# Retention: the half-tile state now carries the running state, and the query product is split by token half

A Trainium2 kernel in raw Bass, reviewed for correctness before it was run.

## The reference

~~~python
import numpy as np
import jax
import jax.numpy as jnp
def _softmax(x, axis=-1):
    return jax.nn.softmax(x, axis=axis)
def _gelu(x):
    return jax.nn.gelu(x, approximate=True)
def _silu(x):
    return jax.nn.silu(x)
def _sigmoid(x):
    return jax.nn.sigmoid(x)
def _layernorm(x, axis=-1, eps=1e-05):
    m = jnp.mean(x, axis=axis, keepdims=True)
    v = jnp.var(x, axis=axis, keepdims=True)
    return (x - m) / jnp.sqrt(v + eps)
def _scatter_add(tgt, idx, src, axis=0):
    return tgt.at[idx].add(src)
def _segment_sum(src, seg, n):
    return jax.ops.segment_sum(src, seg, n)
kernel_name = 'mk_seq_preln_d1_jaxref_r8_6217fe'
def setup_inputs(seed: int=0):
    np.random.seed(seed)
    _w = jnp.asarray
    def _L0_attn_setup():
        import jax, jax.numpy as jnp
        import numpy as np
        D_MODEL = 128
        N_LAYERS = 2
        N_HEADS = 16
        HEAD_DIM = D_MODEL // N_HEADS
        D_FFN = 4 * D_MODEL
        B, L = (4, 128)
        def layer_norm(x, g, b, eps=1e-05):
            mu = jnp.mean(x, axis=-1, keepdims=True)
            var = jnp.var(x, axis=-1, keepdims=True)
            return (x - mu) * jax.lax.rsqrt(var + eps) * g + b
        def make_decay(length):
            gamma = 1.0 - 2.0 ** (-5.0 - jnp.arange(N_HEADS, dtype=jnp.float32))
            n = jnp.arange(length, dtype=jnp.float32)[:, None]
            m = jnp.arange(length, dtype=jnp.float32)[None, :]
            diff = n - m
            pow_ = gamma[:, None, None] ** diff[None]
            return jnp.where(diff[None] >= 0, pow_, 0.0)
        def _forward(x, proj_w, proj_b, reto_w, reto_b, ln1_g, ln1_b, ln2_g, ln2_b, ffn1_w, ffn1_b, ffn2_w, ffn2_b, lnf_g, lnf_b):
            Bx, Lx, _ = x.shape
            D = make_decay(Lx)
            for i in range(N_LAYERS):
                ln_x = layer_norm(x, ln1_g[i], ln1_b[i])
                p = ln_x @ proj_w[i] + proj_b[i]
                q, k, v, xo = jnp.split(p, 4, axis=-1)
                q = q.reshape(Bx, Lx, N_HEADS, HEAD_DIM).transpose(0, 2, 1, 3)
                k = k.reshape(Bx, Lx, N_HEADS, HEAD_DIM).transpose(0, 2, 1, 3)
                v = v.reshape(Bx, Lx, N_HEADS, HEAD_DIM).transpose(0, 2, 1, 3)
                scores = jnp.einsum('bhld,bhmd->bhlm', q, k) * D[None]
                ret = jnp.einsum('bhlm,bhmd->bhld', scores, v)
                ret = ret.transpose(0, 2, 1, 3).reshape(Bx, Lx, D_MODEL)
                ret = ret * jax.nn.silu(xo)
                ret = ret @ reto_w[i] + reto_b[i]
                x = x + ret
                h = layer_norm(x, ln2_g[i], ln2_b[i])
                h = jax.nn.gelu(h @ ffn1_w[i] + ffn1_b[i], approximate=False) @ ffn2_w[i] + ffn2_b[i]
                x = x + h
            return layer_norm(x, lnf_g, lnf_b)
        key = jax.random.key(seed)
        ks = jax.random.split(key, 16)
        s = 0.02
        inp = {'x': jax.random.normal(ks[0], (B, L, D_MODEL), jnp.float32), 'proj_w': jax.random.normal(ks[1], (N_LAYERS, D_MODEL, 4 * D_MODEL), jnp.float32) * s, 'proj_b': jnp.zeros((N_LAYERS, 4 * D_MODEL), jnp.float32), 'reto_w': jax.random.normal(ks[2], (N_LAYERS, D_MODEL, D_MODEL), jnp.float32) * s, 'reto_b': jnp.zeros((N_LAYERS, D_MODEL), jnp.float32), 'ln1_g': jnp.ones((N_LAYERS, D_MODEL), jnp.float32), 'ln1_b': jnp.zeros((N_LAYERS, D_MODEL), jnp.float32), 'ln2_g': jnp.ones((N_LAYERS, D_MODEL), jnp.float32), 'ln2_b': jnp.zeros((N_LAYERS, D_MODEL), jnp.float32), 'ffn1_w': jax.random.normal(ks[3], (N_LAYERS, D_MODEL, D_FFN), jnp.float32) * s, 'ffn1_b': jnp.zeros((N_LAYERS, D_FFN), jnp.float32), 'ffn2_w': jax.random.normal(ks[4], (N_LAYERS, D_FFN, D_MODEL), jnp.float32) * s, 'ffn2_b': jnp.zeros((N_LAYERS, D_MODEL), jnp.float32), 'lnf_g': jnp.ones((D_MODEL,), jnp.float32), 'lnf_b': jnp.zeros((D_MODEL,), jnp.float32)}
        return inp
    _L0_attn_in = _L0_attn_setup()
    def _L0_ffn_setup():
        import jax, jax.numpy as jnp
        import numpy as np
        MAX_VAL = 100.0
        key = jax.random.key(seed)
        k1, k2, k3 = jax.random.split(key, 3)
        B, S, D_IN, D_OUT = (4, 1024, 128, 128)
        x = jax.random.normal(k1, (B, S, D_IN), dtype=jnp.float32)
        weights = jax.random.normal(k2, (D_OUT, D_IN), dtype=jnp.float32)
        scale = jnp.ones((D_OUT,), dtype=jnp.float32)
        bias = jax.random.normal(k3, (D_OUT,), dtype=jnp.float32)
        return {'x': x, 'weights': weights, 'scale': scale, 'bias': bias}
    _L0_ffn_in = _L0_ffn_setup()
    _d = {'L0_attn_x': _L0_attn_in['x'], 'L0_attn_proj_w': _L0_attn_in['proj_w'], 'L0_attn_proj_b': _L0_attn_in['proj_b'], 'L0_attn_reto_w': _L0_attn_in['reto_w'], 'L0_attn_reto_b': _L0_attn_in['reto_b'], 'L0_attn_ln1_g': _L0_attn_in['ln1_g'], 'L0_attn_ln1_b': _L0_attn_in['ln1_b'], 'L0_attn_ln2_g': _L0_attn_in['ln2_g'], 'L0_attn_ln2_b': _L0_attn_in['ln2_b'], 'L0_attn_ffn1_w': _L0_attn_in['ffn1_w'], 'L0_attn_ffn1_b': _L0_attn_in['ffn1_b'], 'L0_attn_ffn2_w': _L0_attn_in['ffn2_w'], 'L0_attn_ffn2_b': _L0_attn_in['ffn2_b'], 'L0_attn_lnf_g': _L0_attn_in['lnf_g'], 'L0_attn_lnf_b': _L0_attn_in['lnf_b'], 'L0_ffn_weights': _L0_ffn_in['weights'], 'L0_ffn_scale': _L0_ffn_in['scale'], 'L0_ffn_bias': _L0_ffn_in['bias']}
    _x0 = _d['L0_attn_x']
    _d['L0_attn_x'] = jax.random.normal(jax.random.fold_in(jax.random.key(seed), 1), (8, 1024, 128), dtype=_x0.dtype)
    del _x0
    return _d
def reference(L0_attn_x, L0_attn_proj_w, L0_attn_proj_b, L0_attn_reto_w, L0_attn_reto_b, L0_attn_ln1_g, L0_attn_ln1_b, L0_attn_ln2_g, L0_attn_ln2_b, L0_attn_ffn1_w, L0_attn_ffn1_b, L0_attn_ffn2_w, L0_attn_ffn2_b, L0_attn_lnf_g, L0_attn_lnf_b, L0_ffn_weights, L0_ffn_scale, L0_ffn_bias):
    def _L0_attn_ref(x, proj_w, proj_b, reto_w, reto_b, ln1_g, ln1_b, ln2_g, ln2_b, ffn1_w, ffn1_b, ffn2_w, ffn2_b, lnf_g, lnf_b):
        import jax, jax.numpy as jnp
        import numpy as np
        D_MODEL = 128
        N_LAYERS = 2
        N_HEADS = 16
        HEAD_DIM = D_MODEL // N_HEADS
        D_FFN = 4 * D_MODEL
        B, L = (4, 128)
        def layer_norm(x, g, b, eps=1e-05):
            mu = jnp.mean(x, axis=-1, keepdims=True)
            var = jnp.var(x, axis=-1, keepdims=True)
            return (x - mu) * jax.lax.rsqrt(var + eps) * g + b
        def make_decay(length):
            gamma = 1.0 - 2.0 ** (-5.0 - jnp.arange(N_HEADS, dtype=jnp.float32))
            n = jnp.arange(length, dtype=jnp.float32)[:, None]
            m = jnp.arange(length, dtype=jnp.float32)[None, :]
            diff = n - m
            pow_ = gamma[:, None, None] ** diff[None]
            return jnp.where(diff[None] >= 0, pow_, 0.0)
        def _forward(x, proj_w, proj_b, reto_w, reto_b, ln1_g, ln1_b, ln2_g, ln2_b, ffn1_w, ffn1_b, ffn2_w, ffn2_b, lnf_g, lnf_b):
            Bx, Lx, _ = x.shape
            D = make_decay(Lx)
            for i in range(N_LAYERS):
                ln_x = layer_norm(x, ln1_g[i], ln1_b[i])
                p = ln_x @ proj_w[i] + proj_b[i]
                q, k, v, xo = jnp.split(p, 4, axis=-1)
                q = q.reshape(Bx, Lx, N_HEADS, HEAD_DIM).transpose(0, 2, 1, 3)
                k = k.reshape(Bx, Lx, N_HEADS, HEAD_DIM).transpose(0, 2, 1, 3)
                v = v.reshape(Bx, Lx, N_HEADS, HEAD_DIM).transpose(0, 2, 1, 3)
                scores = jnp.einsum('bhld,bhmd->bhlm', q, k) * D[None]
                ret = jnp.einsum('bhlm,bhmd->bhld', scores, v)
                ret = ret.transpose(0, 2, 1, 3).reshape(Bx, Lx, D_MODEL)
                ret = ret * jax.nn.silu(xo)
                ret = ret @ reto_w[i] + reto_b[i]
                x = x + ret
                h = layer_norm(x, ln2_g[i], ln2_b[i])
                h = jax.nn.gelu(h @ ffn1_w[i] + ffn1_b[i], approximate=False) @ ffn2_w[i] + ffn2_b[i]
                x = x + h
            return layer_norm(x, lnf_g, lnf_b)
        return _forward(x, proj_w, proj_b, reto_w, reto_b, ln1_g, ln1_b, ln2_g, ln2_b, ffn1_w, ffn1_b, ffn2_w, ffn2_b, lnf_g, lnf_b)
    def _L0_ffn_ref(x, weights, scale, bias):
        import jax, jax.numpy as jnp
        import numpy as np
        MAX_VAL = 100.0
        w = (weights >= 0.0).astype(x.dtype) * 2.0 - 1.0
        y = jnp.einsum('bsi,oi->bso', x, w)
        y = y * scale + bias
        y = jnp.clip(y, -MAX_VAL, MAX_VAL)
        return y
    x = L0_attn_x
    x = x + _L0_attn_ref(_layernorm(x, axis=-1), L0_attn_proj_w, L0_attn_proj_b, L0_attn_reto_w, L0_attn_reto_b, L0_attn_ln1_g, L0_attn_ln1_b, L0_attn_ln2_g, L0_attn_ln2_b, L0_attn_ffn1_w, L0_attn_ffn1_b, L0_attn_ffn2_w, L0_attn_ffn2_b, L0_attn_lnf_g, L0_attn_lnf_b)
    x = x + _L0_ffn_ref(_layernorm(x, axis=-1), L0_ffn_weights, L0_ffn_scale, L0_ffn_bias)
    return x
_drawn_inputs = setup_inputs
def setup_inputs(seed=0):
    import zlib
    import numpy as np
    out = dict(_drawn_inputs(seed))
    spreads = {'L0_attn_proj_b': (0.0, 0.1),
     'L0_attn_reto_b': (0.0, 0.1),
     'L0_attn_ln1_g': (1.0, 0.576),
     'L0_attn_ln1_b': (0.0, 0.336),
     'L0_attn_ln2_g': (1.0, 0.6),
     'L0_attn_ln2_b': (0.0, 0.8),
     'L0_attn_ffn1_b': (0.0, 0.479),
     'L0_attn_ffn2_b': (0.0, 0.1),
     'L0_attn_lnf_g': (1.0, 0.2),
     'L0_attn_lnf_b': (0.0, 0.1),
     'L0_ffn_scale': (1.0, 0.2)}
    factors = {}
    for name, (base, spread) in spreads.items():
        noise = np.random.default_rng([zlib.crc32(name.encode()), seed]).standard_normal(out[name].shape)
        drawn = base * np.exp(spread * noise) if base else spread * noise
        out[name] = jnp.asarray(drawn.astype(out[name].dtype))
    for name, factor in factors.items():
        out[name] = (out[name] * factor).astype(out[name].dtype)
    return out
~~~

## The kernel before

This version passed the check below.

Parts that the change does not touch are left out, as marked.

~~~python
from contextlib import ExitStack
import numpy as np
import concourse.bass as bass
from concourse import mybir
P = 128
BATCH, LENGTH, WIDTH = 8, 1024, 128
HEADS, LAYERS, HIDDEN = 16, 2, 512
DH = WIDTH // HEADS
STREAMS = 2
TILES = BATCH // STREAMS
GROUP = TILES * P
STEPS = LENGTH // P
CHUNK = 32
CHUNKS = P // CHUNK
QUAD = 4
OUTS = 4
HC = HIDDEN // P
EPS = 1e-5
CLIP = 100.0
PHASES = 2 * LAYERS
HALVES = 2
HALF = P // HALVES
PAIR = 2
DEPTH = [HALF - c % (CHUNKS // HALVES) * CHUNK for c in range(CHUNKS)]
S_AT = [QUAD * sum(DEPTH[:c]) for c in range(CHUNKS)]
S_HALF = QUAD * sum(DEPTH) // HALVES
COL_G1, COL_B1, COL_G2, COL_B2 = 0, 2, 4, 6
COL_PB = 8
COL_F1B = COL_PB + LAYERS * OUTS
COLS = COL_F1B + LAYERS * HC
ROW_RB, ROW_F2B, ROW_LG, ROW_LB, ROW_SC, ROW_BI = 0, 2, 4, 5, 6, 7
ROWS = 8
C_DQ, C_DK, C_SM, C_BM, C_ID, C_CM = 0, P, 2 * P, 3 * P, 4 * P, 5 * P
C_JM = C_CM + S_HALF
CONSTS = C_JM + QUAD
F32 = mybir.dt.float32
F32R = mybir.dt.float32r
ALU = mybir.AluOpType
ACT = mybir.ActivationFunctionType
# ... lines 40 to 66 left out
def retention_ffn(nc, x, columns, rows, consts, proj_w, reto_w, ffn1_w, ffn2_w, sign_w, out):
    x_v = x.rearrange("(s j) (t p) d -> s t p j d", s=STREAMS, p=P)
    out_v = out.rearrange("(s j) (t p) d -> s t p j d", s=STREAMS, p=P)
    with ExitStack() as ctx:
        def sb(name, shape, dt=F32):
            return ctx.enter_context(nc.sbuf_tensor(name, shape, dt))
        def bank(name):
            return ctx.enter_context(nc.psum_tensor(name, [P, GROUP], F32))
        def sem(name):
            return ctx.enter_context(nc.semaphore(name))
        col = sb("col", [P, COLS])
        row = sb("row", [P, ROWS, WIDTH])
        con = sb("con", [P, CONSTS])
        wp = sb("wp", [P, LAYERS, OUTS * P])
        wp_g = sb("wp_g", [P, LAYERS, OUTS * P])
# ... lines 82 to 86 left out
        w1_l = sb("w1_l", [P, LAYERS, HIDDEN], F32R)
        w2 = sb("w2", [P, LAYERS, HC, WIDTH])
        wo_in = sb("wo_in", [P, LAYERS, WIDTH])
        wo = sb("wo", [P, LAYERS, WIDTH])
        ws_in = sb("ws_in", [P, WIDTH])
        ws_ge = sb("ws_ge", [P, WIDTH])
        ws = sb("ws", [P, WIDTH])
        pbias = sb("pbias", [P, LAYERS * OUTS])
        hbias = sb("hbias", [P, LAYERS])
        f1bias = sb("f1bias", [P, LAYERS * HC])
        xin = [sb(f"xin{s}", [P, TILES, WIDTH]) for s in range(STREAMS)]
        X = [sb(f"X{s}", [P, TILES, WIDTH]) for s in range(STREAMS)]
        XO = [sb(f"XO{s}", [P, TILES, WIDTH]) for s in range(STREAMS)]
        XRB = [sb(f"XRB{s}", [P, TILES, WIDTH]) for s in range(STREAMS)]
        OUT = [sb(f"OUT{s}", [P, TILES, WIDTH]) for s in range(STREAMS)]
        idle, held = sb("idle", [P, TILES // PAIR]), sb("held", [P, 1])
        st1, st2, st3, st4 = (sb(f"st{n}", [P, TILES, 6]) for n in range(1, 5))
        mv1, mv2, mv3, mv4 = (sb(f"mv{n}", [P, TILES, 2]) for n in range(1, 5))
        X0_PART = 1
        vv1, rs1 = sb("vv1", [P, 2, TILES]), sb("rs1", [P, 2, TILES])
        vv2, vv3, vv4, rs2, rs3, rs4 = (sb(n, [P, TILES]) for n in ("vv2", "vv3", "vv4", "rs2", "rs3", "rs4"))
        power = sb("power", [P, TILES])
        Z1, Z2, Z4 = (sb(f"Z{n}", [P, TILES, WIDTH]) for n in (1, 2, 4))
        z1_h, z2_h, z1_l, z2_l = (sb(n, [P, GROUP], F32R) for n in ("z1_h", "z2_h", "z1_l", "z2_l"))
        z4_t = sb("z4_t", [P, GROUP])
        Y3, YG, YS, YB, YC = (sb(n, [P, TILES, WIDTH]) for n in ("Y3", "YG", "YS", "YB", "YC"))
        U3 = [sb(f"U3{s}", [P, TILES, WIDTH]) for s in range(STREAMS)]
        q_in, k_in, v_in, xo_in, th = (sb(n, [P, TILES, P]) for n in ("q_in", "k_in", "v_in", "xo_in", "th"))
        qd = sb("qd", [P, TILES, P])
        qx = sb("qx", [P, QUAD, TILES, P])
        kx = sb("kx", [P, TILES * CHUNKS, QUAD, CHUNK])
        kt = sb("kt", [P, TILES, WIDTH])
        vt = sb("vt", [P, TILES, WIDTH])
        vh = sb("vh", [P, TILES, WIDTH])
        vx = sb("vx", [P, TILES, CHUNKS, QUAD, CHUNK])
        S = [sb(f"S{n}", [P, HALVES * S_HALF]) for n in range(2)]
        gate = sb("gate", [P, TILES, P])
        gated = sb("gated", [P, TILES, P])
        state = sb("state", [P, LAYERS, STREAMS, TILES, WIDTH])
        state_sum = sb("state_sum", [P, TILES, WIDTH])
        half_state = sb("half_state", [P, TILES, WIDTH])
        hid = sb("hid", [P, HC, TILES, P])
        R = [bank(f"R{n}") for n in range(3)]
        RET = bank("RET")
        M = bank("M")
        F = [bank(f"F{n}") for n in range(2)]
        F2 = bank("F2")
        first_params, params = sem("first_params"), sem("params")
        x_in = [sem(f"x_in{s}") for s in range(STREAMS)]
        stored = [sem(f"stored{s}") for s in range(STREAMS)]
        zeroed = sem("zeroed")
        prep = sem("prep")
        prep_pe = sem("prep_pe")
        prep_dve = sem("prep_dve")
        prep_pool = sem("prep_pool")
        rs0_ok = sem("rs0_ok")
        rs1_ok, rs2_ok, rs3_ok, rs4_ok = (sem(f"rs{n}_ok") for n in range(1, 5))
        ln1, z1_ok, z1_t, z1_hok, z1_lok = (sem(n) for n in ("ln1", "z1_ok", "z1_t", "z1_hok", "z1_lok"))
        ln2, z2_ok, z2_t, z2_hok, z2_lok = (sem(n) for n in ("ln2", "z2_ok", "z2_t", "z2_hok", "z2_lok"))
        projected, proj_out = sem("projected"), sem("proj_out")
        kt_ok, qd_ok, kx_act, kx_dve, qx_ok, x0_ok = (
            sem(n) for n in ("kt_ok", "qd_ok", "kx_act", "kx_dve", "qx_ok", "x0_ok"))
        tm_t, vt_ok, vh_ok, vx_ok = sem("tm_t"), sem("vt_ok"), sem("vh_ok"), sem("vx_ok")
        scored, masked, ret_done = sem("scored"), sem("masked"), sem("ret_done")
        half_summed, half_ok = sem("half_summed"), sem("half_ok")
        summed, sum_out, state_ok = sem("summed"), sem("sum_out"), sem("state_ok")
        gate_ok, gated_ok, reto_done, res1 = (sem(n) for n in ("gate_ok", "gated_ok", "reto_done", "res1"))
        xb1, xb2 = sem("xb1"), sem("xb2")
        ffn1_done, gelu_ok, ffn2_done, res2 = (sem(n) for n in ("ffn1_done", "gelu_ok", "ffn2_done", "res2"))
        ln3, y3_ok, yg_ok, u3_ok, ln4, z4_ok, z4_tt, z4_tok = (
            sem(n) for n in ("ln3", "y3_ok", "yg_ok", "u3_ok", "ln4", "z4_ok", "z4_tt", "z4_tok"))
        signed, ys_ok, yb_ok, yc_ok, out_ok, xrb_ok = (
            sem(n) for n in ("signed", "ys_ok", "yb_ok", "yc_ok", "out_ok", "xrb_ok"))
        ident = con[:, C_ID:C_ID + P]
        FIRST_PARAMS_IN = 16 * 3
        PARAMS_IN = 16 * 5
        PREP_W, PREP_B, PREP_ALL = 1, 3, 10
        PREP_POOL = 2 * 3
        IDENTITY = ACT.Identity
        KX_DVE = 2
        def over_tiles(ap):
            return ap.unsqueeze(1).to_broadcast([P, TILES, ap.shape[-1]])
        def run(eng, play):
            play(Turn(0, -1), True, False, None, None, None)
            for c in range(PHASES):
                play(Turn(0, c), True, True, Turn(0, 2) if c == 3 else None, None, None)
            def turns(i, count):
                for c in range(PHASES):
                    play(Turn(i, c), c < count, True, *(
                        (None, Turn(i, -2), None), (Turn(i, -1), None, Turn(i, -2)),
                        (None, Turn(i, -1), None), (Turn(i, 2), None, Turn(i, -1)))[c])
# ... lines 178 to 180 left out
            turns(last, PHASES - 1)
            play(Turn(last, PHASES), False, False, Turn(last, 3), Turn(last, 2), None)
            play(Turn(last, PHASES + 1), False, False, None, Turn(last, 3), Turn(last, 2))
            play(Turn(last, PHASES + 2), False, False, None, None, Turn(last, 3))
        block = ctx.enter_context(nc.Block())
        @block.sync
        def _(sp):
            sp.dma_start(xin[0][:, :, :], x_v[0, 0]).then_inc(x_in[0], 16)
            sp.dma_start(con[:, :], consts).then_inc(first_params, 16)
            sp.dma_start(wo_in[:, :, :], reto_w.rearrange("l p n -> p l n")).then_inc(params, 16)
            sp.dma_start(ws_in[:, :], sign_w).then_inc(params, 16)
# ... lines 192 to 209 left out
            for s in range(STREAMS):
                sp.wait_ge(stored[s], 16 * (STEPS + 1))
        @block.tensor
        def _(pe):
            def bias(at, w, c):
                return nc.tensor.matmul(F[0][:, at:at + 1], w, col[:, c:c + 1],
                                        start=True, stop=True, skip_group_check=True)
            def other_biases():
                pe.wait_ge(params, PARAMS_IN)
# ... lines 219 to 223 left out
                mm.then_inc(prep_pe, 1)
            def high_passes(dst, w_h, w_l, z_h):
                nc.tensor.matmul(dst, w_h, z_h, start=True, stop=False)
                nc.tensor.matmul(dst, w_l, z_h, start=False, stop=False)
            def low_pass(dst, w_h, z_l):
                return nc.tensor.matmul(dst, w_h, z_l, start=False, stop=True)
            def transposes(dst, src, tiles=range(TILES)):
                for t in tiles:
                    last = nc.tensor.transpose(dst[:, t * P:(t + 1) * P], src[:, t, :], ident)
# ... lines 233 to 252 left out
            def play(s, has_r, has_f, fin, lst, tail):
                r, f = s.after(1), s
                st, ly, fly = r.stream, r.layer, f.layer
                def by_token():
                    pe.wait_ge(proj_out, r.count(OUTS, 2))
# ... lines 258 to 280 left out
                def whole_sums():
                    pe.wait_ge(kt_ok, r.count(1, 1))
                    pe.wait_ge(vt_ok, r.count(1, 1))
                    for t in range(TILES):
                        mm = nc.tensor.matmul(R[2][:, t * P:(t + 1) * P], kt[:, t, :], vt[:, t, :],
                                              start=True, stop=True, skip_group_check=True)
                    mm.then_inc(summed, 1)
                def half_sums():
# ... lines 289 to 293 left out
                    for t in range(TILES):
                        mm = nc.tensor.matmul(M[:, t * P:(t + 1) * P], kt[:, t, :], vh[:, t, :],
                                              start=True, stop=True, skip_group_check=True)
                    mm.then_inc(half_summed, 1)
                def z4_transposes():
                    pe.wait_ge(z4_ok, tail.group(1, 1))
                    if has_f:
                        pe.wait_ge(res1, f.count(2, 2))
                    else:
                        pe.wait_ge(res1, PHASES * STEPS * 2)
                        pe.wait_ge(ys_ok, tail.group(1, 0))
                    transposes(M, Z4).then_inc(z4_tt, 1)
                def last_product():
                    pe.wait_ge(z4_tok, tail.group(1, 1))
                    for t in range(TILES):
                        mm = nc.tensor.matmul(M[:, t * P:(t + 1) * P], z4_t[:, t * P:(t + 1) * P], ws[:, :],
                                              start=True, stop=True, skip_group_check=True)
                    mm.then_inc(signed, 1)
                def scores(t, halves=range(HALVES)):
                    for h in halves:
                        n = HALVES * t + h
                        if n == 0:
                            pe.wait_ge(qx_ok, r.count(1, 1))
                            pe.wait_ge(kx_act, r.count(1, 1))
                            pe.wait_ge(kx_dve, r.count(1, 1))
                            pe.wait_ge(proj_out, r.count(OUTS, 4))
                        elif n == 1:
                            pe.wait_ge(kt_ok, r.count(1, 1))
                        elif n == 2:
                            pe.wait_ge(sum_out, r.count(1, 1))
                        else:
                            pe.wait_ge(masked, r.count(HALVES * TILES, n - 2))
                        for c in range(h * CHUNKS // HALVES, (h + 1) * CHUNKS // HALVES):
                            at, w = S_AT[c] - h * S_HALF, DEPTH[c]
                            mm = nc.tensor.matmul(
                                R[n % 3][:, at:at + QUAD * w].rearrange("p (g n) -> p g n", g=QUAD),
                                kx[:, t * CHUNKS + c, :, :], qx[:, :, t, c * CHUNK:c * CHUNK + w],
                                start=True, stop=True, skip_group_check=True)
                        mm.then_inc(scored, 1)
                def retention(t):
                    if t == 0:
                        if r.past():
                            pe.wait_ge(res1, r.count(2, 0))
                        if r.past(PHASES):
                            pe.wait_ge(state_ok, r.count(1, 1 - PHASES))
                        pe.wait_ge(vx_ok, r.count(1, 1))
                        pe.wait_ge(half_ok, r.count(1, 1))
                        pe.wait_ge(qd_ok, r.count(1, 1))
                    pe.wait_ge(masked, r.count(HALVES * TILES, HALVES * (t + 1)))
                    dst = M if t == TILES - 1 else RET
                    nc.tensor.matmul(dst[:, t * P:(t + 1) * P], state[:, ly, st, t, :], qd[:, t, :],
                                     start=True, stop=False, skip_group_check=True)
                    nc.tensor.matmul(dst[:, t * P + HALF:(t + 1) * P], half_state[:, t, :], qd[:, t, HALF:P],
                                     start=False, stop=False, skip_group_check=True)
                    for c in range(CHUNKS):
                        w = DEPTH[c]
                        for g in range(QUAD):
                            at = S_AT[c] + g * w
                            mm = nc.tensor.matmul(
                                dst[g * CHUNK:(g + 1) * CHUNK, t * P + c * CHUNK:t * P + c * CHUNK + w],
                                vx[:, t, c, g, :], S[t % 2][:, at:at + w],
                                start=False, stop=(c == CHUNKS - 1), skip_group_check=True)
                    mm.then_inc(ret_done, 1)
                def ffn2(t):
                    if t == 0:
                        pe.wait_ge(gelu_ok, f.count(HC, HC))
                        pe.wait_ge(z2_lok, f.count(1, 1))
                    for c in range(HC):
                        mm = nc.tensor.matmul(F2[:, t * P:(t + 1) * P], hid[:, c, t, :], w2[:, fly, c, :],
                                              start=(c == 0), stop=(c == HC - 1), skip_group_check=True)
                    if t == TILES - 1:
                        mm.then_inc(ffn2_done, 1)
                def output_projection():
                    for h, dst in enumerate((RET, M)):
                        pe.wait_ge(gated_ok, r.count(2, h + 1))
                        for t in range(h * PAIR, (h + 1) * PAIR):
                            mm = nc.tensor.matmul(dst[:, t * P:(t + 1) * P], gated[:, t, :], wo[:, ly, :],
                                                  start=True, stop=True, skip_group_check=True)
                        mm.then_inc(reto_done, 1)
                if has_r:
                    project(r, 1)
                    project(r, 2)
                if tail is not None:
                    z4_transposes()
                if has_r:
                    by_token()
                    project(r, 3)
                if tail is not None:
                    last_product()
                if has_r:
                    whole_sums()
                if has_f:
                    z2_transposes()
# ... lines 387 to 430 left out
        def _(act):
            def high_part(dst, src):
                return nc.scalar.activation(dst, src, ACT.Copy)
            def z1_high(r):
                act.wait_ge(z1_t, r.count(1, 1))
                if r.past():
                    act.wait_ge(projected, r.count(OUTS, 0))
                high_part(z1_h[:, :], F[1][:, :]).then_inc(z1_hok, 1)
            def by_tile(ap):
                return ap.rearrange("p (t n) -> p t n", t=TILES)
            def projection(r, n):
                act.wait_ge(projected, r.count(OUTS, n + 1))
                at = r.layer * OUTS + n
                src = by_tile(R[n % 3][:, :])
                ins = nc.scalar.activation((q_in, k_in, v_in, xo_in)[n][:, :, :], src, IDENTITY,
                                           bias=pbias[:, at:at + 1])
# ... lines 447 to 460 left out
            def play(s, has_r, has_f, fin, lst, tail):
# ... lines 462 to 470 left out
                def values():
                    act.wait_ge(tm_t, r.count(2, 2))
                    nc.scalar.activation(vt[:, :, :], by_tile(R[2][:, :]), ACT.Copy).then_inc(vt_ok, 1)
                    act.wait_ge(vt_ok, r.count(1, 1))
                    nc.scalar.activation(vh[0:HALF, :, :], vt[0:HALF, :, :], ACT.Copy).then_inc(vh_ok, 1)
                def spread_values(c):
                    if c == 0:
# ... lines 478 to 538 left out
        def _(dve):
            def statistics(src, st, mv, chain, value, rows=None, at=None):
                for h in range(TILES // PAIR):
                    if rows is not None:
# ... lines 543 to 546 left out
                for h in range(TILES // PAIR):
                    dve.wait_ge(chain, value(h + 1))
                    nc.vector.memset(idle[:, h:h + 1], 0.0)
                    for t in range(h * PAIR, (h + 1) * PAIR):
                        ins = nc.vector.bn_aggr(mv[:, t, :], st[:, t, :])
                ins.then_inc(chain, 1)
                dve.wait_ge(chain, value(3))
            def normalise(dst, src, mv, rs, tiles=range(TILES)):
                for t in tiles:
                    ins = nc.vector.tensor_scalar(dst[:, t, :], src[:, t, :], mv[:, t, 0:1], rs[:, t:t + 1],
                                                  ALU.subtract, ALU.mult)
                return ins
            def shifted(dst, mv):
                return nc.vector.tensor_scalar(dst, mv[:, :, 1], EPS, None, ALU.add)
            def first_norm(r):
                st = r.stream
                if r.layer == 0:
                    dve.wait_ge(x_in[st], r.step(16, 16))
                    statistics(xin[st], st1, mv1, ln1, lambda k: r.count(4, k))
                    shifted(vv1[:, X0_PART, :], mv1)
                    nc.vector.tensor_scalar(vv1[:, 0, :], mv1[:, :, 1], 1.0 + EPS, EPS * EPS,
                                            ALU.mult, ALU.add).then_inc(ln1, 1)
                else:
                    dve.wait_ge(res2, r.count(1, -1))
                    statistics(X[st], st1, mv1, ln1, lambda k: r.count(4, k))
                    shifted(vv1[:, 0, :], mv1).then_inc(ln1, 1)
            def first_normalise(r):
# ... lines 574 to 578 left out
            def input_normalise(r):
                if r.layer == 0:
                    dve.wait_ge(rs0_ok, r.group(1, 1))
                    normalise(X[r.stream], xin[r.stream], mv1, rs1[:, X0_PART, :]).then_inc(x0_ok, 1)
            def low_part(r, dst, src, high, sem_h, sem_l):
                dve.wait_ge(sem_h, r.count(1, 1))
                nc.vector.tensor_tensor(dst[:, :], src[:, :], high[:, :].bitcast(F32), ALU.subtract).then_inc(sem_l, 1)
            def by_tile(ap):
                return ap.rearrange("p (t n) -> p t n", t=TILES)
            def other_biases():
                dve.wait_ge(prep_pe, 2)
                nc.vector.tensor_tensor(pbias[:, OUTS:], F[0][:, OUTS:LAYERS * OUTS], col[:, COL_PB + OUTS:COL_F1B],
                                        ALU.add).then_inc(prep, 1)
                nc.vector.tensor_tensor(f1bias[:, :], F[0][:, LAYERS * OUTS:LAYERS * (OUTS + HC)],
                                        col[:, COL_F1B:COL_F1B + LAYERS * HC], ALU.add).then_inc(prep, 1)
                dve.wait_ge(prep, PREP_ALL - 1)
                nc.vector.tensor_scalar(hbias[:, 1:2], pbias[:, 2 * OUTS - 1:2 * OUTS], 0.5, None,
                                        ALU.mult).then_inc(prep, 1)
            def play(s, has_r, has_f, fin, lst, tail):
                r, f = s.after(1), s
                st, ly, fst = r.stream, r.layer, f.stream
                def add_retention():
                    dve.wait_ge(xb1, f.count(1, 1))
                    for h, src in enumerate((RET, M)):
                        dve.wait_ge(reto_done, f.count(2, h + 1))
                        pair = slice(h * PAIR, (h + 1) * PAIR)
                        nc.vector.tensor_tensor(X[fst][:, pair, :], by_tile(src[:, :])[:, pair, :], X[fst][:, pair, :],
                                                ALU.add).then_inc(res1, 1)
                def second_norm():
                    statistics(X[fst], st2, mv2, ln2, lambda k: f.count(4, k), res1, lambda k: f.count(2, k))
# ... lines 609 to 611 left out
                        dve.wait_ge(z2_t, f.count(1, 0))
                    for h in range(TILES // PAIR):
                        dve.wait_ge(rs2_ok, f.count(2, h + 1))
                        normalise(Z2, X[fst], mv2, rs2, range(h * PAIR, (h + 1) * PAIR)).then_inc(z2_ok, 1)
                def add_feed_forward():
                    dve.wait_ge(ffn2_done, f.count(1, 1))
                    dve.wait_ge(xb2, f.count(1, 1))
                    dst = XO if f.layer == LAYERS - 1 else X
                    nc.vector.tensor_tensor(dst[fst][:, :, :], by_tile(F2[:, :]), X[fst][:, :, :],
                                            ALU.add).then_inc(res2, 1)
                def decayed_queries():
                    dve.wait_ge(proj_out, r.count(OUTS, 1))
                    if r.past():
                        dve.wait_ge(ret_done, r.count(TILES, 0))
                    nc.vector.tensor_tensor(qd[:, :, :], q_in[:, :, :], over_tiles(con[:, C_DQ:C_DQ + P]),
                                            ALU.mult).then_inc(qd_ok, 1)
                def keys_by_token():
                    dve.wait_ge(tm_t, r.count(2, 1))
                    if r.past():
                        dve.wait_ge(half_summed, r.count(1, 0))
                    nc.vector.tensor_tensor(kt[:, :, :], by_tile(R[1][:, :]), over_tiles(con[:, C_DK:C_DK + P]),
                                            ALU.mult).then_inc(kt_ok, 1)
                def keys(j):
                    if j == 0:
                        dve.wait_ge(proj_out, r.count(OUTS, 2))
                        if r.past():
                            dve.wait_ge(scored, r.count(HALVES * TILES, 0))
                    k = k_in[:, :, :].rearrange("p t (c n) -> p (t c) n", c=CHUNKS)
                    ins = nc.vector.tensor_scalar(kx[:, :, j, :], k, con[:, C_JM + j:C_JM + j + 1], None, ALU.mult)
                    if j == KX_DVE - 1:
                        ins.then_inc(kx_dve, 1)
                def gates():
                    dve.wait_ge(proj_out, r.count(OUTS, 4))
                    if r.past():
                        dve.wait_ge(gated_ok, r.count(2, 0))
                    nc.vector.scalar_tensor_tensor(out=gate[:, :, :], in0=th[:, :, :], scalar=1.0, in1=xo_in[:, :, :],
                                                   op0=ALU.add, op1=ALU.mult).then_inc(gate_ok, 1)
                def half_sums():
                    dve.wait_ge(half_summed, r.count(1, 1))
                    if r.past():
                        dve.wait_ge(ret_done, r.count(TILES, 0))
                    nc.vector.tensor_tensor(half_state[:, :, :], by_tile(M[:, :]), over_tiles(con[:, C_BM:C_BM + P]),
                                            ALU.mult).then_inc(half_ok, 1)
                def whole_sums():
                    dve.wait_ge(summed, r.count(1, 1))
                    if r.past():
                        dve.wait_ge(state_ok, r.count(1, 0))
                    nc.vector.tensor_tensor(state_sum[:, :, :], by_tile(R[2][:, :]), state[:, ly, st, :, :],
                                            ALU.add).then_inc(sum_out, 1)
                def mask(t, halves=range(HALVES)):
                    if 0 in halves and (t >= 2 or r.past()):
                        dve.wait_ge(ret_done, r.count(TILES, t - 1))
                    for h in halves:
                        n = HALVES * t + h
                        dve.wait_ge(scored, r.count(HALVES * TILES, n + 1))
                        nc.vector.tensor_tensor(S[t % 2][:, h * S_HALF:(h + 1) * S_HALF], R[n % 3][:, 0:S_HALF],
                                                con[:, C_CM:C_CM + S_HALF], ALU.mult).then_inc(masked, 1)
                def apply_gates():
                    dve.wait_ge(gate_ok, r.count(1, 1))
                    if r.past():
                        dve.wait_ge(reto_done, r.count(2, 0))
                    first, last = slice(0, TILES - 1), slice(TILES - 1, TILES)
                    dve.wait_ge(ret_done, r.count(TILES, TILES - 1))
                    nc.vector.tensor_tensor(gated[:, first, :], by_tile(RET[:, :])[:, first, :], gate[:, first, :],
                                            ALU.mult).then_inc(gated_ok, 1)
                    dve.wait_ge(ret_done, r.count(TILES, TILES))
                    nc.vector.tensor_tensor(gated[:, last, :], by_tile(M[:, :])[:, last, :], gate[:, last, :],
                                            ALU.mult).then_inc(gated_ok, 1)
                def final_norm():
                    dve.wait_ge(res2, fin.count(1, 1))
                    statistics(XO[fin.stream], st3, mv3, ln3, lambda k: fin.group(4, k))
                    shifted(vv3[:, :], mv3).then_inc(ln3, 1)
                def final_normalise():
                    dve.wait_ge(rs3_ok, fin.group(1, 1))
                    if fin.past_groups():
                        dve.wait_ge(yg_ok, fin.group(1, 0))
                    normalise(Y3, XO[fin.stream], mv3, rs3).then_inc(y3_ok, 1)
                def last_norm():
                    dve.wait_ge(u3_ok, lst.group(1, 1))
                    statistics(U3[lst.stream], st4, mv4, ln4, lambda k: lst.group(4, k))
                    shifted(vv4[:, :], mv4).then_inc(ln4, 1)
                def last_normalise():
                    dve.wait_ge(rs4_ok, lst.group(1, 1))
                    normalise(Z4, U3[lst.stream], mv4, rs4).then_inc(z4_ok, 1)
                def scale_last():
                    dve.wait_ge(signed, tail.group(1, 1))
                    nc.vector.tensor_tensor(YS[:, :, :], by_tile(M[:, :]), over_tiles(row[:, ROW_SC, :]),
                                            ALU.mult).then_inc(ys_ok, 1)
                def add_row(dst, a, n, op=ALU.add):
                    return nc.vector.tensor_tensor(dst[:, :, :], a[:, :, :], over_tiles(row[:, n, :]), op)
                def residual_input():
                    dve.wait_ge(y3_ok, fin.group(1, 1))
                    add_row(YG, Y3, ROW_LG, ALU.mult).then_inc(yg_ok, 1)
                    dve.wait_ge(yg_ok, fin.group(1, 1))
                    dve.wait_ge(xrb_ok, fin.group(1, 1))
                    nc.vector.tensor_tensor(U3[fin.stream][:, :, :], YG[:, :, :], XRB[fin.stream][:, :, :],
                                            ALU.add).then_inc(u3_ok, 1)
                def output():
                    dve.wait_ge(ys_ok, tail.group(1, 1))
# ... lines 711 to 715 left out
                    nc.vector.tensor_tensor(OUT[tail.stream][:, :, :], YC[:, :, :], U3[tail.stream][:, :, :],
                                            ALU.add).then_inc(out_ok, 1)
                if not has_f:
                    if fin is not None:
# ... lines 720 to 784 left out
            def split_weights(w, gain, w_g, w_h, w_l, before):
                nc.vector.tensor_scalar(w_g[:, 0, :], w[:, 0, :], col[:, gain:gain + 1], None,
                                        ALU.mult).then_inc(prep_dve, 1)
                dve.wait_ge(prep_dve, before + 1)
                nc.vector.tensor_copy(w_h[:, 0, :], w_g[:, 0, :]).then_inc(prep_dve, 1)
# ... lines 790 to 795 left out
            nc.vector.tensor_tensor(pbias[:, 0:OUTS], F[0][:, 0:OUTS], col[:, COL_PB:COL_PB + OUTS],
                                    ALU.add).then_inc(prep, 1)
            dve.wait_ge(prep, 2)
            nc.vector.tensor_scalar(hbias[:, 0:1], pbias[:, OUTS - 1:OUTS], 0.5, None, ALU.mult).then_inc(prep, 1)
            low_part(Turn(0, 0), z1_l, F[1], z1_h, z1_hok, z1_lok)
            dve.wait_ge(params, PARAMS_IN)
            nc.vector.tensor_scalar(wo[:, :, :], wo_in[:, :, :], 0.5, None, ALU.mult).then_inc(prep, 1)
            nc.vector.tensor_scalar(ws_ge[:, :], ws_in[:, :], 0.0, 2.0, ALU.is_ge, ALU.mult).then_inc(prep, 1)
            dve.wait_ge(prep, 5)
            nc.vector.tensor_scalar(ws[:, :], ws_ge[:, :], -1.0, None, ALU.add).then_inc(prep, 1)
            split_weights(w1, COL_G2, w1_g, w1_h, w1_l, 2)
            dve.wait_ge(zeroed, 2)
            run(dve, play)
        @block.gpsimd
        def _(pool):
            def add_row(dst, a, n, op=ALU.add):
                return nc.gpsimd.tensor_tensor(dst[:, :, :], a[:, :, :], over_tiles(row[:, n, :]), op)
            def inverse_root(dst, src, ready, value, done):
                pool.wait_ge(ready, value)
                nc.gpsimd.tensor_tensor(dst, src, power[:, 0:dst.shape[1]], ALU.pow).then_inc(done, 1)
            def carry_wait():
                nc.gpsimd.tensor_tensor(held[:, :], power[:, 0:1], power[:, 0:1], ALU.mult)
            def input_copy(r):
                st = r.stream
                pool.wait_ge(x_in[st], r.step(16, 16))
                if r.past_groups(STREAMS):
                    pool.wait_ge(u3_ok, r.group(1, -1))
                add_row(XRB[st], xin[st], ROW_LB).then_inc(xrb_ok, 1)
            def first_root(r):
                inverse_root(rs1[:, 0, :], vv1[:, 0, :], ln1, r.count(4, 4), rs1_ok)
# ... lines 826 to 833 left out
            def play(s, has_r, has_f, fin, lst, tail):
                r, f = s.after(1), s
                st, ly = r.stream, r.layer
                def residual_input():
                    pool.wait_ge(y3_ok, fin.group(1, 1))
                    add_row(YG, Y3, ROW_LG, ALU.mult).then_inc(yg_ok, 1)
                    pool.wait_ge(yg_ok, fin.group(1, 1))
                    pool.wait_ge(xrb_ok, fin.group(1, 1))
                    nc.gpsimd.tensor_tensor(U3[fin.stream][:, :, :], YG[:, :, :], XRB[fin.stream][:, :, :],
                                            ALU.add).then_inc(u3_ok, 1)
                def output():
                    pool.wait_ge(ys_ok, tail.group(1, 1))
# ... lines 846 to 851 left out
                    nc.gpsimd.tensor_tensor(OUT[tail.stream][:, :, :], YC[:, :, :], U3[tail.stream][:, :, :],
                                            ALU.add).then_inc(out_ok, 1)
                if has_f:
                    for h in range(TILES // PAIR):
# ... lines 856 to 871 left out
                if has_r:
# ... lines 873 to 875 left out
                    nc.gpsimd.tensor_tensor(state[:, ly, st, :, :], state_sum[:, :, :],
                                            over_tiles(con[:, C_SM:C_SM + P]), ALU.mult).then_inc(state_ok, 1)
            nc.gpsimd.memset(power[:, :], -0.5)
            nc.gpsimd.memset(qx[:, :, :, :], 0.0).then_inc(zeroed, 1)
# ... lines 880 to 887 left out
            for n, (w, gain, w_g, w_h, w_l) in enumerate(((wp, COL_G1, wp_g, wp_h, wp_l), (w1, COL_G2, w1_g, w1_h, w1_l))):
                nc.gpsimd.tensor_scalar(w_g[:, 1, :], w[:, 1, :], col[:, gain + 1:gain + 2], None,
                                        ALU.mult).then_inc(prep_pool, 1)
                pool.wait_ge(prep_pool, 3 * n + 1)
                nc.gpsimd.tensor_copy(w_h[:, 1, :], w_g[:, 1, :]).then_inc(prep_pool, 1)
# ... lines 893 to 917 left out
def kernel(**inputs):
# ... lines 919 to 934 left out
    args = [nc.dram_tensor(n + "_dram", v.shape, mybir.dt.from_np(v.dtype), kind="ExternalInput").ap()
            for n, v in arrays.items()]
    out = nc.dram_tensor("out_dram", arrays["x"].shape, F32, kind="ExternalOutput").ap()
# ... lines 938 to 941 left out
~~~

## The change

Each tile's inter-chunk retention used two products: the running `state` against all 128 queries, then `half_state` added for the last 64. The change folds the running state into `half_state` on the vector engine, through a new buffer `half_sum`. The tensor engine then multiplies `state` by the first 64 queries only and the combined `half_state` by the last 64, so the two products cover disjoint columns and 64 columns of matmul per tile are saved.

~~~diff
--- before.py
+++ after.py
@@ -123,8 +123,9 @@
         gate = sb("gate", [P, TILES, P])
         gated = sb("gated", [P, TILES, P])
         state = sb("state", [P, LAYERS, STREAMS, TILES, WIDTH])
         state_sum = sb("state_sum", [P, TILES, WIDTH])
+        half_sum = sb("half_sum", [P, TILES, WIDTH])
         half_state = sb("half_state", [P, TILES, WIDTH])
         hid = sb("hid", [P, HC, TILES, P])
         R = [bank(f"R{n}") for n in range(3)]
         RET = bank("RET")
@@ -336,16 +337,16 @@
                             pe.wait_ge(res1, r.count(2, 0))
                         if r.past(PHASES):
                             pe.wait_ge(state_ok, r.count(1, 1 - PHASES))
                         pe.wait_ge(vx_ok, r.count(1, 1))
-                        pe.wait_ge(half_ok, r.count(1, 1))
+                        pe.wait_ge(half_ok, r.count(2, 2))
                         pe.wait_ge(qd_ok, r.count(1, 1))
                     pe.wait_ge(masked, r.count(HALVES * TILES, HALVES * (t + 1)))
                     dst = M if t == TILES - 1 else RET
-                    nc.tensor.matmul(dst[:, t * P:(t + 1) * P], state[:, ly, st, t, :], qd[:, t, :],
+                    nc.tensor.matmul(dst[:, t * P:t * P + HALF], state[:, ly, st, t, :], qd[:, t, 0:HALF],
                                      start=True, stop=False, skip_group_check=True)
                     nc.tensor.matmul(dst[:, t * P + HALF:(t + 1) * P], half_state[:, t, :], qd[:, t, HALF:P],
-                                     start=False, stop=False, skip_group_check=True)
+                                     start=True, stop=False, skip_group_check=True)
                     for c in range(CHUNKS):
                         w = DEPTH[c]
                         for g in range(QUAD):
                             at = S_AT[c] + g * w
@@ -647,12 +648,15 @@
                     nc.vector.scalar_tensor_tensor(out=gate[:, :, :], in0=th[:, :, :], scalar=1.0, in1=xo_in[:, :, :],
                                                    op0=ALU.add, op1=ALU.mult).then_inc(gate_ok, 1)
                 def half_sums():
                     dve.wait_ge(half_summed, r.count(1, 1))
+                    nc.vector.tensor_tensor(half_sum[:, :, :], by_tile(M[:, :]), over_tiles(con[:, C_BM:C_BM + P]),
+                                            ALU.mult).then_inc(half_ok, 1)
+                    dve.wait_ge(half_ok, r.count(2, 1))
                     if r.past():
                         dve.wait_ge(ret_done, r.count(TILES, 0))
-                    nc.vector.tensor_tensor(half_state[:, :, :], by_tile(M[:, :]), over_tiles(con[:, C_BM:C_BM + P]),
-                                            ALU.mult).then_inc(half_ok, 1)
+                    nc.vector.tensor_tensor(half_state[:, :, :], half_sum[:, :, :], state[:, ly, st, :, :],
+                                            ALU.add).then_inc(half_ok, 1)
                 def whole_sums():
                     dve.wait_ge(summed, r.count(1, 1))
                     if r.past():
                         dve.wait_ge(state_ok, r.count(1, 0))
~~~

## The check

The check is the build for the chip, then a run in the instruction-level simulator with its race detector on. The run must end, and the outputs must be finite and agree with the reference within bounds. The ways it can end:

A. it passes
B. a data race: two accesses to the same memory (SBUF, PSUM or DRAM) that nothing orders, a PSUM bank conflict among them
C. a semaphore race: a wait that different increments can meet, or an increment or clear that is not ordered with a wait and can change what the wait sees
D. deadlock or hang: instructions wait on each other for ever, whether the build finds the cycle, the simulator stops, or the run times out
E. NaN or inf turns up in an output or on the way
F. wrong values: finite, but they differ from the reference by more than the check allows
G. a read of memory that was never written or still holds another tile's data, or an access out of bounds
H. the build refuses the kernel: no space, an operand or instruction that the hardware rules do not allow, or a check of the builder such as low-precision accumulation
I. the chip stops the program with an error

## The review, before the run

**PSUM accumulation in `retention` (highest risk).** Per tile, the first product writes `dst[:, t * P:t * P + HALF]` with `start=True, stop=False`. The second writes `dst[:, t * P + HALF:(t + 1) * P]`, now also with `start=True`. Both lie in one bank: a tile is 128 fp32 and the bank holds 512. Both outputs span all 128 partitions, so all four quadrants.

The Trainium skill's PSUM page says a starting matmul clears the written-bits of the whole 2 KiB bank on every quadrant it touches, not only of its own columns. A later non-starting matmul overwrites wherever the bit is clear.

Trace of t = 0, which lands in `RET`:
- The state product writes columns 0..63 and sets their bits.
- The half_state product clears the bits of columns 0..511, writes 64..127 and sets those bits.
- Chunk c = 0 has `DEPTH[0]` = 64 and writes columns 0..63 with `start=False`, one quadrant per g. The bits are clear, so it overwrites and the state product is lost.
- Chunk c = 1 adds to columns 32..63, whose bits c = 0 has just set.
- Chunks c = 2 (64..127) and c = 3 (96..127) add to the half_state product correctly.

So the first 64 tokens of every tile keep only their local scores and lose the carried state. The old code issued the second product with `start=False`, so each tile had a single clear. `skip_group_check=True` disables the group check that might have objected. Clearing the bits of earlier tiles in `RET` is harmless, because those groups are complete.

**Size of the error.** At the first step `state` is zero and nothing is lost. The other 7 of 8 steps lose the history, in both layers. The slowest heads barely decay over 1024 tokens, so the missing term can exceed the local one. It passes through the gate, `wo`, two norms and a 128-term sign product. A few hundredths at the residual become tenths at the output, well beyond rounding.

**`half_ok` counts.** Two increments per turn, both on the vector engine. It waits for `r.count(2, 1)` before reading `half_sum`, and the tensor engine waits for `r.count(2, 2)`. No visible wait keeps the old scale of one per turn.

**`half_sum`.** The read after the write is ordered by `half_ok`. The next turn's overwrite follows `half_summed`, which the tensor engine raises after its earlier wait for both increments. Safe.

**`half_state`.** The wait on `ret_done`, `r.count(TILES, 0)`, still precedes the overwrite. Safe.

**`M`.** The first vector op reads it. `retention` waits for the later second increment before tile 3 writes `M`. Safe.

**`state`, the new vector read.** The value needed was written four turns earlier. The previous turn's `whole_sums` already waited for `state_ok` up to two turns back, so the order of `half_sums` and `whole_sums` does not matter. The initial zeroing had to be ordered for `whole_sums` already. GpSimd's overwrite must already follow this turn's retention reads, and retention now follows `half_ok` = 2, so the new read is covered. The exact GpSimd wait is not shown.

**Deadlock.** The only new wait is on the vector engine's own preceding op. No cycle.

**Space and operands.** `half_sum` adds 2 KiB per partition to roughly 160 KiB. The first op has one PSUM input and the second has none. Shapes are [128, 4, 128] throughout.

**Algebra.** `(state + half)ᵀ q` on the last 64 columns equals the old sum; only the accumulation flag breaks it.

**Least trusted place.** The second `start=True` in `retention`. The remaining doubt is whether the simulator clears bits over the whole bank or only over the columns written.

Chances: A 0.09, B 0.03, C 0.01, D 0.01, E 0.01, F 0.82, G 0.01, H 0.02, I 0.00

Forecast: F

## The result

The version gave wrong values.

~~~text
output 0 (8, 1024, 128): relative error 1.671e-01 (under 2e-2 is asked for); farthest at (7, 681, 124): -35.77936553955078 for -2.605372428894043
~~~

## The repair

A later version passed the same check. Against the failing version:

~~~diff
--- before.py
+++ after.py
@@ -339,19 +339,19 @@
                             pe.wait_ge(state_ok, r.count(1, 1 - PHASES))
                         pe.wait_ge(vx_ok, r.count(1, 1))
                         pe.wait_ge(half_ok, r.count(2, 2))
                         pe.wait_ge(qd_ok, r.count(1, 1))
                     pe.wait_ge(masked, r.count(HALVES * TILES, HALVES * (t + 1)))
                     dst = M if t == TILES - 1 else RET
                     nc.tensor.matmul(dst[:, t * P:t * P + HALF], state[:, ly, st, t, :], qd[:, t, 0:HALF],
                                      start=True, stop=False, skip_group_check=True)
                     nc.tensor.matmul(dst[:, t * P + HALF:(t + 1) * P], half_state[:, t, :], qd[:, t, HALF:P],
-                                     start=True, stop=False, skip_group_check=True)
+                                     start=False, stop=False, skip_group_check=True)
                     for c in range(CHUNKS):
                         w = DEPTH[c]
                         for g in range(QUAD):
                             at = S_AT[c] + g * w
                             mm = nc.tensor.matmul(
                                 dst[g * CHUNK:(g + 1) * CHUNK, t * P + c * CHUNK:t * P + c * CHUNK + w],
                                 vx[:, t, c, g, :], S[t % 2][:, at:at + w],
                                 start=False, stop=(c == CHUNKS - 1), skip_group_check=True)
                     mm.then_inc(ret_done, 1)
~~~

## Why

The fault is the flag pair in `retention`. The state product writes `dst[:, t * P:t * P + HALF]` with `start=True, stop=False`. The half_state product next writes `dst[:, t * P + HALF:(t + 1) * P]` and, in this version, also has `start=True`. Their columns are disjoint, but both lie in one bank and both outputs cover all 128 partitions.

The Trainium skill's PSUM page states that a starting matmul clears the written-bits of the whole 2 KiB bank on every quadrant it touches, and leaves the data. A matmul without the flag adds where the bit is set and overwrites where it is clear.

Order of events for one tile, with columns counted from `t * P` and `DEPTH` equal to [64, 32, 64, 32]:

1. The state product clears the bank's bits, writes 0..63 and sets their bits.
2. The half_state product clears the bank's bits again, writes 64..127 and sets those bits.
3. Chunk 0 writes 0..63 with `start=False`. The bits are clear, so it overwrites. Over the four values of `g` it covers all four quadrants, and the state product is gone.
4. Chunk 1 adds into 32..63, whose bits chunk 0 has set. Chunks 2 and 3 add correctly onto the half_state product.

The first 64 tokens of each tile thus keep only their scores within the half and lose the running state. At the first step of a stream the state is zero and nothing is lost; from the second step on, history is missing in both layers. All values are finite and no access is unordered, so only the comparison objects, at 1.671e-01 against 2e-2.

The farthest element fits. Token 681 is 5 × 128 + 41, so it lies at step 5 and position 41, in the first half of its tile. Batch 7 is stream 1, tile 3, the tile that goes to `M`. This is one point and not proof. Errors can also reach second-half tokens, because layer two builds keys and values from layer one's damaged output.

The repair is one line: the half_state product returns to `start=False`. The state product has just cleared the whole bank, so the bits of 64..127 are clear. The half_state product overwrites there and sets the bits, and those of 0..63 stay set. All four chunks then add. This cures the fault: the lost term is really summed, and no check is loosened.

The later state products in `RET` still clear the bits of earlier tiles there. That is harmless, because each such group has already received its last matmul.

The rest of the change is unaltered in the passing version: `half_sum`, the two `half_ok` increments per turn with the wait `r.count(2, 2)`, the addition of `state` on the vector engine, and the column split of the state product. That run clears them.

The evidence does not show the PSUM bits or an intermediate of `retention`, so the trace above rests on the stated rule. How the relative error is computed, and how the error spreads over tokens, is not shown.

## On a chip

The fault would do harm on the chip as well: the state term of the first half of each tile would be lost with no error raised. This rests on the Trainium skill's PSUM page, which reports measuring on trn2 that a second starting matmul in a bank and quadrant makes the first group's next accumulating matmul overwrite; this kernel itself was not run on a chip.

## The review in hindsight

The review was right in both cause and letter. The step that decided it was to treat `start=True` as acting on the bank and quadrants rather than on the columns written, and then to follow the bits through the four chunks: "The bits are clear, so it overwrites and the state product is lost." It named the second `start=True` as the least trusted place, and the repair changes exactly that flag.

It also kept the other new parts, `half_sum`, `half_ok` and the read of `state`, on the safe side. The passing version leaves them as they were.

One estimate was loose. "A few hundredths at the residual become tenths at the output" was not derived from the code, and the farthest element is off by about 33. The letter needed only an error beyond the bound, which the run showed; read as an absolute size, the estimate was far too small at that element.

## What to carry to other kernels

When one accumulating product is split into two over disjoint columns, check whether both halves lie in the same PSUM bank and quadrants. If later matmuls still accumulate into the first half, a start issued for the second half in the same bank and quadrants makes the next of them overwrite. Here the second half's first matmul runs without the flag and overwrites, because the first half's start has just cleared its bits; before copying this, check that such a start covers every quadrant the second half writes and that no matmul has set the bits of those columns since. Trace the written-bits through every later accumulating matmul, since disjoint columns give no protection against a start in the same bank and quadrant, and a mistake can yield finite wrong numbers with no error.
